# A change to a kernel

A Trainium2 kernel in Tile for eight cores. Each change is traced through the code before it is run; then its result is given, and at the end why.

## The inputs

From the reference program:

~~~python
kernel_name = 'mk_flamingo_gated_d1_seqx_r2_3557a7'
~~~

The reference program's inputs, by name, type and shape, before any split over the cores:

~~~text
x: bfloat16 [16, 512, 512]
ctx_1024: bfloat16 [16, 512, 512]
g_xattn: bfloat16 [1]
g_ffn: bfloat16 [1]
L0_xattn_Wq: bfloat16 [512, 1024]
L0_xattn_Wk: bfloat16 [512, 1024]
L0_xattn_Wv: bfloat16 [512, 1024]
L0_xattn_Wo: bfloat16 [1024, 512]
L0_ffn_W_r: bfloat16 [512, 512]
L0_ffn_W_k: bfloat16 [512, 512]
L0_ffn_W_v: bfloat16 [512, 512]
L0_ffn_mu_r: bfloat16 [512]
L0_ffn_mu_k: bfloat16 [512]
~~~

## The kernel

This version passes the check below.

~~~python
from concourse import mybir
import concourse.bass as bass
from concourse.libnrt import PhysicalAddress, get_dma_mask_from_physical, logical_to_physical_core_id
F32 = mybir.dt.float32
BF = mybir.dt.bfloat16
I32 = mybir.dt.int32
AF = mybir.ActivationFunctionType
ALU = mybir.AluOpType
B = 2
S = 512
D = 512
H = 16
NP = 8
VW = 66
EPS = 1e-5
CLAMP = 60.0
def input_shard_spec():
    ax = ("core_a", "core_b", "hbm")
    return {"x": (ax, None, None), "ctx_1024": (ax, None, None)}
def kernel(tc, ins, outs):
    nc = tc.nc
    out = outs[0]
    x_d, c_d = ins["x"], ins["ctx_1024"]
    groups = [list(range(8))]
    with (
        tc.sbuf_pool(name="const", bufs=1) as cst,
        tc.sbuf_pool(name="work", bufs=2) as wk,
        tc.sbuf_pool(name="recv", bufs=1) as rp,
        tc.psum_pool(name="ps_s", bufs=2) as ps_s,
        tc.psum_pool(name="ps_m", bufs=2) as ps_m,
        tc.psum_pool(name="ps_o", bufs=1) as ps_o,
        tc.psum_pool(name="ps_t", bufs=1) as ps_t,
    ):
        x_sb = [cst.tile([128, 4, D], BF, name=f"x{b}") for b in range(B)]
        c_sb = [wk.tile([128, 4, D], BF, name="raw", bufs=3) for b in range(B)]
        wq = cst.tile([128, 4, 1024], BF, name="wq")
        wk_ = cst.tile([128, 4, 1024], BF, name="wk_")
        wv = cst.tile([128, 4, 1024], BF, name="wv")
        wo = cst.tile([128, 8, D], BF, name="wo")
        wfrT = cst.tile([128, 4, D], BF, name="wfrT")
        wfkT = cst.tile([128, 4, D], BF, name="wfkT")
        wfvT = cst.tile([128, 4, D], BF, name="wfvT")
        def load_act(dst, src, b, lo=0, hi=4):
            nc.sync.dma_start(out=dst[:, lo:hi, :],
                              in_=src[b].rearrange("(t p) d -> p t d", p=128)[:, lo:hi, :])
        def load_w(dst, name, lo=None, hi=None):
            src = ins[name].rearrange("(c p) n -> p c n", p=128)
            if lo is None:
                nc.sync.dma_start(out=dst[:], in_=src)
            else:
                nc.sync.dma_start(out=dst[:, :, lo:hi], in_=src[:, :, lo:hi])
        load_act(c_sb[0], c_d, 0, 0, 2)
        load_act(c_sb[0], c_d, 0, 2, 4)
        load_act(x_sb[0], x_d, 0)
        load_w(wk_, "L0_xattn_Wk", 0, 512)
        load_w(wq, "L0_xattn_Wq", 0, 512)
        load_w(wv, "L0_xattn_Wv", 0, 512)
        load_w(wk_, "L0_xattn_Wk", 512, 1024)
        load_w(wq, "L0_xattn_Wq", 512, 1024)
        load_w(wv, "L0_xattn_Wv", 512, 1024)
        mu = cst.tile([128, 2, 4], BF, name="mu")
        g_raw = cst.tile([128, 2], BF, name="g_raw")
        wfk = wk.tile([128, 4, D], BF, name="raw", bufs=3)
        load_w(wfk, "L0_ffn_W_k")
        load_act(c_sb[1], c_d, 1)
        load_act(x_sb[1], x_d, 1)
        load_w(wo, "L0_xattn_Wo")
        nc.sync.dma_start(out=mu[:, 0, :], in_=ins["L0_ffn_mu_r"].rearrange("(c p) -> p c", p=128))
        nc.sync.dma_start(out=mu[:, 1, :], in_=ins["L0_ffn_mu_k"].rearrange("(c p) -> p c", p=128))
        nc.sync.dma_start(out=g_raw[:, 0:1], in_=ins["g_xattn"][:].partition_broadcast(128))
        nc.sync.dma_start(out=g_raw[:, 1:2], in_=ins["g_ffn"][:].partition_broadcast(128))
        wfr = wk.tile([128, 4, D], BF, name="raw", bufs=3)
        load_w(wfr, "L0_ffn_W_r")
        wfv = wk.tile([128, 4, D], BF, name="raw", bufs=3)
        load_w(wfv, "L0_ffn_W_v")
        ident = cst.tile([128, 128], BF, name="ident")
        nc.gpsimd.memset(ident[:], 1.0)
        nc.gpsimd.affine_select(ident[:], ident[:], [[-1, 128]], ALU.is_equal, 0.0,
                                base=0, channel_multiplier=1)
        vaug = [cst.tile([128, 4, H, VW], BF, name=f"vaug{b}") for b in range(B)]
        nc.gpsimd.memset(vaug[0][:, :, :, 64:66], 1.0)
        band = cst.tile([128, 2, 384], BF, name="band")
        nc.gpsimd.memset(band[:], 8.0 * CLAMP)
        for lo, sgn in ((0, -1), (256, 1)):
            blk = band[:, :, lo:lo + 128]
            nc.gpsimd.affine_select(blk, blk, [[0, 2], [sgn, 128]], ALU.is_ge, -16384.0,
                                    base=0, channel_multiplier=-sgn)
        nc.gpsimd.memset(vaug[1][:, :, :, 64:66], 1.0)
        every = [rp.tile([128, 7, D], BF, name=f"every{i}") for i in range(4)]
        for e in every:
            nc.gpsimd.memset(e[:].rearrange("p r d -> p (r d)").bitcast(F32), 0.0)
        muf = cst.tile([128, 2, 4], F32, name="muf")
        mub = cst.tile([128, 4, 128], BF, name="mub")
        gt = cst.tile([128, 2], F32, name="gt")
        rcs = cst.tile([128, 32, 4], F32, name="rcs")
        def small_consts():
            nc.vector.tensor_copy(muf[:], mu[:])
            nc.gpsimd.tensor_copy(mub[:], mu[:, 1, :].unsqueeze(2).to_broadcast([128, 4, 128]))
            nc.scalar.activation(gt[:], g_raw[:], AF.Tanh)
            nc.vector.tensor_scalar(gt[:, 1:2], gt[:, 1:2], 0.5, None, ALU.mult)
        def rstd_of(eng, var, n):
            v = wk.tile([128, n], F32, name=f"nv{n}")
            eng.tensor_scalar(v[:], var, EPS, None, ALU.add)
            y = wk.tile([128, n], F32, name=f"ny{n}", bufs=4)
            yi = y[:].bitcast(I32)
            eng.tensor_scalar(yi, v[:].bitcast(I32), -0.5, float(0x5F3759DF), ALU.mult, ALU.add)
            q = wk.tile([128, n], F32, name=f"nq{n}")
            for _ in range(2):
                eng.tensor_tensor(q[:], y[:], y[:], ALU.mult)
                eng.tensor_tensor(q[:], q[:], v[:], ALU.mult)
                eng.tensor_scalar(q[:], q[:], -0.5, 1.5, ALU.mult, ALU.add)
                eng.tensor_tensor(y[:], y[:], q[:], ALU.mult)
            return y
        def transpose_block(dst, src, on_act=False):
            pt = ps_t.tile([128, 512], BF, name="pt")
            for c in range(4):
                nc.tensor.transpose(pt[:, c * 128:(c + 1) * 128], src[:, c * 128:(c + 1) * 128], ident[:])
            res = pt[:, 0:512].rearrange("p (c t) -> p c t", c=4)
            if on_act:
                nc.scalar.activation(dst, res, AF.Copy)
            else:
                nc.vector.tensor_copy(dst, res)
        def stats(mv, src):
            st = wk.tile([128, 6], F32, name="st")
            nc.vector.bn_stats(st[:], src)
            nc.vector.bn_aggr(mv, st[:])
        cT = [None] * B
        xnT = [None] * B
        def prep_c(b, ts, on_act):
            if cT[b] is None:
                cT[b] = wk.tile([128, 4, S], BF, name="cT")
            for t in ts:
                transpose_block(cT[b][:, :, t * 128:(t + 1) * 128], c_sb[b][:, t, :], on_act)
        mv4 = {}
        def prep_x_stats(b, eng):
            mv = wk.tile([128, 4, 2], F32, name="mv4")
            for t in range(4):
                stats(mv[:, t, :], x_sb[b][:, t, :])
            mv4[b] = (mv, rstd_of(eng, mv[:, :, 1], 4))
        def prep_x(b, ts):
            if xnT[b] is None:
                xnT[b] = wk.tile([128, 4, S], BF, name="xnT")
            mv, rs = mv4[b]
            for t in ts:
                xn = wk.tile([128, D], BF, name="xn", bufs=2)
                nc.vector.tensor_scalar(xn[:], x_sb[b][:, t, :], mv[:, t, 0:1], rs[:, t:t + 1],
                                        ALU.subtract, ALU.mult)
                transpose_block(xnT[b][:, :, t * 128:(t + 1) * 128], xn[:], on_act=t % 2 == 1)
        def transpose_weight(raw, dst):
            for t in range(4):
                transpose_block(dst[:, :, t * 128:(t + 1) * 128], raw[:, t, :], on_act=t % 2 == 1)
        def proj_v(b, t, n):
            pm = ps_m.tile([128, 512], F32, name="pm")
            for c in range(4):
                nc.tensor.matmul(pm[:], lhsT=cT[b][:, c, t * 128:(t + 1) * 128],
                                 rhs=wv[:, c, n * 512:(n + 1) * 512], start=c == 0, stop=c == 3)
            nc.scalar.activation(vaug[b][:, t, n * 8:(n + 1) * 8, 0:64],
                                 pm[:].rearrange("p (h d) -> p h d", h=8), AF.Copy)
        kT, qT = {}, {}
        def proj(dst, nm, w, src, b, p):
            pm = ps_m.tile([128, 512], F32, name="pm")
            for c in range(4):
                nc.tensor.matmul(pm[:], lhsT=w[:, c, p * 128:(p + 1) * 128], rhs=src[b][:, c, :],
                                 start=c == 0, stop=c == 3)
            t = wk.tile([128, S], BF, name=nm, bufs=12)
            nc.scalar.activation(t[:], pm[:], AF.Copy)
            dst[b, p] = t
        def proj_k(b, p):
            proj(kT, "kT", wk_, cT, b, p)
        def proj_q(b, p):
            proj(qT, "qT", wq, xnT, b, p)
        def kblocks(i):
            return [j for j in (i - 1, i, i + 1) if 0 <= j < 4]
        def scores(b, i, p):
            js = kblocks(i)
            w = 128 * len(js)
            k, q = kT[b, p], qT[b, p]
            sp = ps_s.tile([128, 2, 512], F32, name="sp")
            for n, j in enumerate(js):
                for h in range(2):
                    nc.tensor.matmul(sp[:, h, n * 128:(n + 1) * 128],
                                     lhsT=k[64 * h:64 * h + 64, j * 128:(j + 1) * 128],
                                     rhs=q[64 * h:64 * h + 64, i * 128:(i + 1) * 128], start=True, stop=True)
            sc = wk.tile([128, 2, 384], F32, name="sc", bufs=3)
            off = 128 if i == 0 else 0
            nc.vector.scalar_tensor_tensor(sc[:, :, 0:w], sp[:, :, 0:w], -8.0 * CLAMP,
                                           band[:, :, off:off + w], ALU.max, ALU.min)
            return sc
        def expo(b, i, p, sc):
            w = 128 * len(kblocks(i))
            PT = wk.tile([128, 2, 384], BF, name="PT", bufs=4)
            nc.scalar.activation(PT[:, :, 0:w], sc[:, :, 0:w], AF.Exp, scale=0.125)
            return PT
        ons, pos, ots = {}, {}, {}
        def attend(b, i, p, PT):
            js = kblocks(i)
            r = b * 4 + i
            if p == 0:
                ons[r] = wk.tile([128, 1024], BF, name="on", bufs=2)
            if p % 2 == 0:
                pos[r] = ps_o.tile([128, 4, 65], F32, name="po")
            po = pos[r]
            for h in range(2):
                for n, j in enumerate(js):
                    nc.tensor.matmul(po[:, 2 * (p % 2) + h, :], lhsT=PT[:, h, n * 128:(n + 1) * 128],
                                     rhs=vaug[b][:, j, 2 * p + h, 0:65],
                                     start=n == 0, stop=n == len(js) - 1)
            if p % 2:
                rc = rcs[:, r * 4 + p // 2, :].unsqueeze(2)
                nc.vector.reciprocal(rc, po[:, :, 64:65])
                g = p // 2
                nc.vector.tensor_tensor(ons[r][:, g * 256:(g + 1) * 256].rearrange("p (h d) -> p h d", h=4),
                                        po[:, :, 0:64], rc.to_broadcast([128, 4, 64]), ALU.mult)
        def flip_on(r, half):
            if half == 0:
                ots[r] = wk.tile([128, 8, 128], BF, name="ot", bufs=2)
            transpose_block(ots[r][:, 4 * half:4 * half + 4, :], ons[r][:, 512 * half:512 * half + 512])
        x1s = {}
        x2T = {}
        mixed, kss, sgs = {}, {}, {}
        def out_proj(b, t):
            r = b * 4 + t
            pm = ps_m.tile([128, 512], F32, name="pm")
            for p in range(NP):
                nc.tensor.matmul(pm[:], lhsT=ots[r][:, p, :], rhs=wo[:, p, :],
                                 start=p == 0, stop=p == NP - 1)
            pms[r] = pm
        pms, xns = {}, {}
        def norm2(b, t):
            r = b * 4 + t
            x1 = wk.tile([128, D], F32, name="x1", bufs=3)
            nc.vector.scalar_tensor_tensor(x1[:], pms.pop(r)[:], gt[:, 0:1], x_sb[b][:, t, :], ALU.mult, ALU.add)
            x1s[r] = x1
            st = wk.tile([128, 6], F32, name="st")
            nc.vector.bn_stats(st[:], x1[:])
            mv = wk.tile([128, 2], F32, name="mv1", bufs=4)
            nc.vector.bn_aggr(mv[:], st[:])
            rs = rstd_of(nc.gpsimd, mv[:, 1:2], 1)
            nb = wk.tile([128, 1], F32, name="nb", bufs=4)
            nc.gpsimd.tensor_tensor(nb[:], mv[:, 0:1], rs[:], ALU.mult)
            nc.gpsimd.tensor_scalar(nb[:], nb[:], -1.0, None, ALU.mult)
            xns[r] = (rs, nb)
        def apply2(b, t):
            r = b * 4 + t
            rs, nb = xns[r]
            xn = wk.tile([128, D], BF, name="xn", bufs=2)
            nc.scalar.activation(xn[:], x1s[r][:], AF.Identity, bias=nb[:], scale=rs[:])
            xns[r] = xn
        def turn(b, t):
            r = b * 4 + t
            x2 = wk.tile([128, 4, 130], BF, name="x2T", bufs=3)
            if t == 0:
                nc.gpsimd.memset(x2[:, :, 0:2], 0.0)
            else:
                nc.gpsimd.tensor_copy(x2[:, :, 0:2], x2T[r - 1][:, :, 128:130])
            transpose_block(x2[:, :, 2:130], xns.pop(r)[:], on_act=True)
            x2T[r] = x2
        def mix(b, t):
            r = b * 4 + t
            cur = x2T[r][:, :, 2:130]
            prv = x2T[r][:, :, 1:129]
            df = wk.tile([128, 4, 128], BF, name="df", bufs=2)
            nc.vector.tensor_tensor(df[:], cur, prv, ALU.subtract)
            xr = wk.tile([128, 4, 128], BF, name="xr", bufs=2)
            xk = wk.tile([128, 4, 128], BF, name="xk", bufs=2)
            nc.vector.tensor_tensor(xk[:], df[:], mub[:], ALU.mult)
            nc.vector.tensor_tensor(xk[:], xk[:], prv, ALU.add)
            for c in range(4):
                nc.gpsimd.tensor_scalar(xr[:, c, :], df[:, c, :], muf[:, 0, c:c + 1], None, ALU.mult)
            nc.gpsimd.tensor_tensor(xr[:], xr[:], prv, ALU.add)
            mixed[r] = (xr, xk)
        def ffn_k(b, t):
            xr, xk = mixed[b * 4 + t]
            pk = ps_m.tile([128, 512], F32, name="pm")
            for n in range(4):
                for c in range(4):
                    nc.tensor.matmul(pk[:, n * 128:(n + 1) * 128], lhsT=wfkT[:, c, n * 128:(n + 1) * 128],
                                     rhs=xk[:, c, :], start=c == 0, stop=c == 3)
            ka = wk.tile([128, 512], F32, name="ka", bufs=1)
            nc.scalar.activation(ka[:], pk[:], AF.Relu)
            ks = wk.tile([128, 512], BF, name="ks")
            nc.scalar.activation(ks[:], ka[:], AF.Square)
            kss[b * 4 + t] = ks
        def ffn_r(b, t):
            xr, xk = mixed[b * 4 + t]
            pr = ps_m.tile([128, 512], F32, name="pm")
            for c in range(4):
                nc.tensor.matmul(pr[:], lhsT=xr[:, c, :], rhs=wfrT[:, c, :], start=c == 0, stop=c == 3)
            sg = wk.tile([128, D], F32, name="sg")
            nc.scalar.activation(sg[:], pr[:], AF.Tanh, scale=0.5)
            sgs[b * 4 + t] = sg
        def ffn_v(b, t):
            ks = kss.pop(b * 4 + t)
            pv = ps_m.tile([128, 512], F32, name="pm")
            for c in range(4):
                nc.tensor.matmul(pv[:], lhsT=ks[:, c * 128:(c + 1) * 128], rhs=wfvT[:, c, :], start=c == 0, stop=c == 3)
            pms[b * 4 + t] = pv
        def finish(b, t):
            sg, pv = sgs.pop(b * 4 + t), pms.pop(b * 4 + t)
            nc.vector.scalar_tensor_tensor(sg[:], sg[:], 1.0, pv[:], ALU.add, ALU.mult)
            y = wk.tile([128, D], BF, name="y")
            nc.vector.scalar_tensor_tensor(y[:], sg[:], gt[:, 1:2], x1s[b * 4 + t][:], ALU.mult, ALU.add)
            return y
        outv = out.rearrange("(r b) s d -> b s r d", r=8)
        def gather(cc, b, t, y):
            rows = slice(t * 128, (t + 1) * 128)
            nc.sync.dma_start(out=outv[b, rows, 0, :], in_=y[:])
            for arm in tc.SwitchCoreId([mybir.EngineType.Pool], n=256):
                first = arm.logical - arm.logical % 8
                phys = [logical_to_physical_core_id(first + r, arm.node_id_4, trn_type="TRN2") for r in range(8)]
                masks = [get_dma_mask_from_physical(p, phys[0]) for p in phys]
                r = arm.logical % 8
                if r:
                    to = PhysicalAddress.from_phys(phys[0])
                    cc.remote_dma(every[t][:, r - 1, :], y[:], remote_sem=cc.sems[t], pid=to.pnc,
                                  routing_id=to.rid, dma_engine_mask=masks[r])
                else:
                    if t == 0:
                        cc.wait_entry_barrier(synchronizes=[e[:] for e in every])
                    inc = sum(bin(m).count("1") for m in masks[1:])
                    cc.wait_inc(cc.sems[t], inc, acquire=[every[t][:]])
            nc.sync.dma_start(out=outv[b, rows, 1:8, :], in_=every[t][:])
        def gathers():
            for b in range(B):
                with tc.collective(replica_groups=groups, shared_outs=[e[:] for e in every], sems=4,
                                   stream=f"post{b}") as cc:
                    for t in range(4):
                        yield
                        gather(cc, b, t, finish(b, t))
            yield
        gath = gathers()
        next(gath)
        NU = 64
        units = [(r // 4, r % 4, p) for r in range(8) for p in range(NP)]
        A, Z = {}, {}
        def put(where, n, *fs):
            where.setdefault(n, []).extend(fs)
        L = lambda f, *a: (lambda: f(*a))
        for p in range(1, NP):
            put(Z, p - 1, L(proj_k, 0, p), L(proj_q, 0, p))
        put(Z, 0, L(proj_v, 0, 0, 0))
        put(Z, 1, L(proj_v, 0, 1, 0))
        put(Z, 3, L(proj_v, 0, 0, 1))
        put(Z, 4, L(proj_v, 0, 1, 1))
        put(Z, 5, small_consts, L(prep_x_stats, 1, nc.gpsimd))
        for k, f in enumerate((L(proj_v, 0, 2, 0), L(prep_c, 1, (0, 1), True), L(prep_x, 1, (0,)),
                               L(proj_v, 0, 2, 1), L(prep_c, 1, (2, 3), True), L(transpose_weight, wfk, wfkT),
                               L(proj_v, 0, 3, 0), L(transpose_weight, wfr, wfrT), L(proj_v, 0, 3, 1),
                               L(transpose_weight, wfv, wfvT), L(prep_x, 1, (1,)), L(prep_x, 1, (2,)),
                               L(prep_x, 1, (3,)))):
            put(Z, 7 + k, f)
        for p in range(NP):
            put(Z, 21 + 2 * p, L(proj_k, 1, p))
            put(Z, 22 + 2 * p, L(proj_q, 1, p))
        put(Z, 31, L(proj_v, 1, 0, 0))
        put(Z, 32, L(proj_v, 1, 1, 0))
        put(Z, 36, L(proj_v, 1, 0, 1))
        put(Z, 37, L(proj_v, 1, 1, 1))
        put(Z, 39, L(proj_v, 1, 2, 0))
        put(Z, 41, L(proj_v, 1, 2, 1))
        put(Z, 46, L(proj_v, 1, 3, 0))
        put(Z, 48, L(proj_v, 1, 3, 1))
        for r in range(8):
            b, t = r // 4, r % 4
            n = 8 * r
            for off, f in ((6, L(flip_on, r, 0)), (10, L(flip_on, r, 1)), (11, L(out_proj, b, t)),
                           (12, L(norm2, b, t)), (13, L(apply2, b, t)), (14, L(turn, b, t)),
                           (15, L(mix, b, t)), (16, L(ffn_k, b, t)), (17, L(ffn_r, b, t)),
                           (18, L(ffn_v, b, t)), (19, lambda: next(gath))):
                put(A, n + off, f)
        E = mybir.EngineType
        with tc.manual_schedule(engines={E.PE, E.Activation, E.DVE, E.Pool}):
            prep_c(0, range(4), True)
            prep_x_stats(0, nc.vector)
            proj_k(0, 0)
            prep_x(0, range(4))
            proj_q(0, 0)
            scs, PTs = {}, {}
            for n in range(max(A) + 1):
                if 1 <= n <= NU:
                    PTs[n - 1] = expo(*units[n - 1], scs.pop(n - 1))
                if n < NU:
                    scs[n] = scores(*units[n])
                for f in A.get(n, ()):
                    f()
                if 2 <= n < NU + 2:
                    attend(*units[n - 2], PTs.pop(n - 2))
                for f in Z.get(n, ()):
                    f()
~~~

## The check

Each version is built for the chip and then run in the instruction-level simulator with its race detector on. The run must end, and the outputs must be finite and agree with the reference within bounds. A version can fail by a data race, a semaphore race, a deadlock, NaN or inf, wrong values, a read of memory that it has not written, or a refusal by the build. The simulator fills memory that was never written with NaN and refuses most reads of bytes that still belong to an earlier tile. Tile gives a tile its slot at its first write; tiles of one tag take their slots in the order in which the code first writes them, while other ready work may be reordered; a deadlock over slots is found when the kernel is built. The race detector takes semaphore waits and drains, with what follows from them, as order. Queue order serves between TensorE's matmuls and transposes, except in the row-tile case below; on another engine it does not order a compute instruction's write after an earlier compute instruction's read, whatever the distance. It also counts as data races, when nothing orders them, two engines on one PSUM bank and 32-partition quadrant, reads included; two matmuls from different row tiles of one tiling mode into one bank and quadrant; and two Pool instructions in which different Q7 cores both read or both write the same 16 partitions, the cores being counted from each operand's start partition. A wait on an engine's compute instruction covers its earlier compute instructions. Most reads of SBUF or PSUM bytes last written under another tensor's name are refused, padding included.

## Change 1, to the kernel above

~~~diff
--- before.py
+++ after.py
@@ -51,7 +51,8 @@
                 nc.sync.dma_start(out=dst[:, :, lo:hi], in_=src[:, :, lo:hi])
         load_act(c_sb[0], c_d, 0, 0, 2)
         load_act(c_sb[0], c_d, 0, 2, 4)
-        load_act(x_sb[0], x_d, 0)
+        load_act(x_sb[0], x_d, 0, 0, 2)
+        load_act(x_sb[0], x_d, 0, 2, 4)
         load_w(wk_, "L0_xattn_Wk", 0, 512)
         load_w(wq, "L0_xattn_Wq", 0, 512)
         load_w(wv, "L0_xattn_Wv", 0, 512)
@@ -89,28 +90,28 @@
         every = [rp.tile([128, 7, D], BF, name=f"every{i}") for i in range(4)]
         for e in every:
             nc.gpsimd.memset(e[:].rearrange("p r d -> p (r d)").bitcast(F32), 0.0)
-        muf = cst.tile([128, 2, 4], F32, name="muf")
-        mub = cst.tile([128, 4, 128], BF, name="mub")
+        mub = cst.tile([128, 2, 4, 128], BF, name="mub")
         gt = cst.tile([128, 2], F32, name="gt")
         rcs = cst.tile([128, 32, 4], F32, name="rcs")
         def small_consts():
-            nc.vector.tensor_copy(muf[:], mu[:])
-            nc.gpsimd.tensor_copy(mub[:], mu[:, 1, :].unsqueeze(2).to_broadcast([128, 4, 128]))
+            nc.gpsimd.tensor_copy(mub[:], mu[:].unsqueeze(3).to_broadcast([128, 2, 4, 128]))
             nc.scalar.activation(gt[:], g_raw[:], AF.Tanh)
             nc.vector.tensor_scalar(gt[:, 1:2], gt[:, 1:2], 0.5, None, ALU.mult)
-        def rstd_of(eng, var, n):
-            v = wk.tile([128, n], F32, name=f"nv{n}")
-            eng.tensor_scalar(v[:], var, EPS, None, ALU.add)
+        def rstd_guess(var, n):
+            v = wk.tile([128, n], F32, name=f"nv{n}", bufs=3)
+            nc.vector.tensor_scalar(v[:], var, EPS, None, ALU.add)
             y = wk.tile([128, n], F32, name=f"ny{n}", bufs=4)
-            yi = y[:].bitcast(I32)
-            eng.tensor_scalar(yi, v[:].bitcast(I32), -0.5, float(0x5F3759DF), ALU.mult, ALU.add)
+            nc.vector.tensor_scalar(y[:].bitcast(I32), v[:].bitcast(I32), -0.5, float(0x5F3759DF), ALU.mult, ALU.add)
+            return v, y
+        def rstd_step(v, y, n):
             q = wk.tile([128, n], F32, name=f"nq{n}")
-            for _ in range(2):
-                eng.tensor_tensor(q[:], y[:], y[:], ALU.mult)
-                eng.tensor_tensor(q[:], q[:], v[:], ALU.mult)
-                eng.tensor_scalar(q[:], q[:], -0.5, 1.5, ALU.mult, ALU.add)
-                eng.tensor_tensor(y[:], y[:], q[:], ALU.mult)
-            return y
+            if n == 1:
+                nc.vector.scalar_tensor_tensor(q[:], y[:], y[:], v[:], ALU.mult, ALU.mult)
+            else:
+                nc.vector.tensor_tensor(q[:], y[:], y[:], ALU.mult)
+                nc.vector.tensor_tensor(q[:], q[:], v[:], ALU.mult)
+            nc.vector.tensor_scalar(q[:], q[:], -0.5, 1.5, ALU.mult, ALU.add)
+            nc.vector.tensor_tensor(y[:], y[:], q[:], ALU.mult)
         def transpose_block(dst, src, on_act=False):
             pt = ps_t.tile([128, 512], BF, name="pt")
             for c in range(4):
@@ -126,29 +127,48 @@
             nc.vector.bn_aggr(mv, st[:])
         cT = [None] * B
         xnT = [None] * B
-        def prep_c(b, ts, on_act):
+        def flip_many(dst, srcs, pt, act, dve):
+            for k, src in enumerate(srcs):
+                for c in range(4):
+                    o = k * 512 + c * 128
+                    nc.tensor.transpose(pt[:, o:o + 128], src[:, c * 128:(c + 1) * 128], ident[:])
+            res = pt.rearrange("p (t c q) -> p t c q", t=len(srcs), c=4)
+            out = dst.rearrange("p c (t q) -> p t c q", t=len(srcs))
+            for t in range(len(srcs)):
+                if t < act:
+                    nc.scalar.activation(out[:, t], res[:, t], AF.Copy)
+                else:
+                    nc.vector.tensor_copy(out[:, t], res[:, t])
+        def flip_pair(dst, srcs, act):
+            pt = ps_m.tile([128, 512], F32, name="pm")[:].bitcast(BF)
+            flip_many(dst, srcs, pt, act, 2 - act)
+        def prep_c(b, t):
             if cT[b] is None:
                 cT[b] = wk.tile([128, 4, S], BF, name="cT")
+            flip_pair(cT[b][:, :, t * 128:t * 128 + 256], [c_sb[b][:, t + k, :] for k in range(2)], 2)
+        mv4 = {}
+        def prep_x_stats(b, ts):
+            if b not in mv4:
+                mv4[b] = wk.tile([128, 4, 2], F32, name="mv4")
             for t in ts:
-                transpose_block(cT[b][:, :, t * 128:(t + 1) * 128], c_sb[b][:, t, :], on_act)
-        mv4 = {}
-        def prep_x_stats(b, eng):
-            mv = wk.tile([128, 4, 2], F32, name="mv4")
-            for t in range(4):
-                stats(mv[:, t, :], x_sb[b][:, t, :])
-            mv4[b] = (mv, rstd_of(eng, mv[:, :, 1], 4))
-        def prep_x(b, ts):
+                stats(mv4[b][:, t, :], x_sb[b][:, t, :])
+        def prep_x_rstd(b):
+            mv = mv4[b]
+            v, y = rstd_guess(mv[:, :, 1], 4)
+            rstd_step(v, y, 4)
+            rstd_step(v, y, 4)
+            mv4[b] = (mv, y)
+        def prep_x(b, t, act=1):
             if xnT[b] is None:
                 xnT[b] = wk.tile([128, 4, S], BF, name="xnT")
             mv, rs = mv4[b]
-            for t in ts:
-                xn = wk.tile([128, D], BF, name="xn", bufs=2)
-                nc.vector.tensor_scalar(xn[:], x_sb[b][:, t, :], mv[:, t, 0:1], rs[:, t:t + 1],
+            xn = wk.tile([128, 2, D], BF, name="xn2")
+            for k in range(2):
+                nc.vector.tensor_scalar(xn[:, k, :], x_sb[b][:, t + k, :], mv[:, t + k, 0:1], rs[:, t + k:t + k + 1],
                                         ALU.subtract, ALU.mult)
-                transpose_block(xnT[b][:, :, t * 128:(t + 1) * 128], xn[:], on_act=t % 2 == 1)
-        def transpose_weight(raw, dst):
-            for t in range(4):
-                transpose_block(dst[:, :, t * 128:(t + 1) * 128], raw[:, t, :], on_act=t % 2 == 1)
+            flip_pair(xnT[b][:, :, t * 128:t * 128 + 256], [xn[:, k, :] for k in range(2)], act)
+        def transpose_weight(raw, dst, t):
+            flip_pair(dst[:, :, t * 128:t * 128 + 256], [raw[:, t + k, :] for k in range(2)], 1)
         def proj_v(b, t, n):
             pm = ps_m.tile([128, 512], F32, name="pm")
             for c in range(4):
@@ -235,11 +255,20 @@
             nc.vector.bn_stats(st[:], x1[:])
             mv = wk.tile([128, 2], F32, name="mv1", bufs=4)
             nc.vector.bn_aggr(mv[:], st[:])
-            rs = rstd_of(nc.gpsimd, mv[:, 1:2], 1)
+            xns[r] = mv
+        def norm2b(b, t):
+            r = b * 4 + t
+            mv = xns[r]
+            v, y = rstd_guess(mv[:, 1:2], 1)
+            rstd_step(v, y, 1)
+            xns[r] = (mv, v, y)
+        def norm2c(b, t):
+            r = b * 4 + t
+            mv, v, y = xns[r]
+            rstd_step(v, y, 1)
             nb = wk.tile([128, 1], F32, name="nb", bufs=4)
-            nc.gpsimd.tensor_tensor(nb[:], mv[:, 0:1], rs[:], ALU.mult)
-            nc.gpsimd.tensor_scalar(nb[:], nb[:], -1.0, None, ALU.mult)
-            xns[r] = (rs, nb)
+            nc.vector.scalar_tensor_tensor(nb[:], mv[:, 0:1], -1.0, y[:], ALU.mult, ALU.mult)
+            xns[r] = (y, nb)
         def apply2(b, t):
             r = b * 4 + t
             rs, nb = xns[r]
@@ -252,7 +281,7 @@
             if t == 0:
                 nc.gpsimd.memset(x2[:, :, 0:2], 0.0)
             else:
-                nc.gpsimd.tensor_copy(x2[:, :, 0:2], x2T[r - 1][:, :, 128:130])
+                nc.vector.tensor_copy(x2[:, :, 0:2], x2T[r - 1][:, :, 128:130])
             transpose_block(x2[:, :, 2:130], xns.pop(r)[:], on_act=True)
             x2T[r] = x2
         def mix(b, t):
@@ -263,10 +292,9 @@
             nc.vector.tensor_tensor(df[:], cur, prv, ALU.subtract)
             xr = wk.tile([128, 4, 128], BF, name="xr", bufs=2)
             xk = wk.tile([128, 4, 128], BF, name="xk", bufs=2)
-            nc.vector.tensor_tensor(xk[:], df[:], mub[:], ALU.mult)
+            nc.vector.tensor_tensor(xk[:], df[:], mub[:, 1], ALU.mult)
             nc.vector.tensor_tensor(xk[:], xk[:], prv, ALU.add)
-            for c in range(4):
-                nc.gpsimd.tensor_scalar(xr[:, c, :], df[:, c, :], muf[:, 0, c:c + 1], None, ALU.mult)
+            nc.gpsimd.tensor_tensor(xr[:], df[:], mub[:, 0], ALU.mult)
             nc.gpsimd.tensor_tensor(xr[:], xr[:], prv, ALU.add)
             mixed[r] = (xr, xk)
         def ffn_k(b, t):
@@ -322,10 +350,12 @@
             nc.sync.dma_start(out=outv[b, rows, 1:8, :], in_=every[t][:])
         def gathers():
             for b in range(B):
+                yield
                 with tc.collective(replica_groups=groups, shared_outs=[e[:] for e in every], sems=4,
                                    stream=f"post{b}") as cc:
                     for t in range(4):
-                        yield
+                        if t:
+                            yield
                         gather(cc, b, t, finish(b, t))
             yield
         gath = gathers()
@@ -337,18 +367,23 @@
             where.setdefault(n, []).extend(fs)
         L = lambda f, *a: (lambda: f(*a))
         for p in range(1, NP):
-            put(Z, p - 1, L(proj_k, 0, p), L(proj_q, 0, p))
+            put(Z, p - 1, L(proj_q, 0, p))
+        for p in range(4, NP):
+            put(Z, p - 2, L(proj_k, 0, p))
         put(Z, 0, L(proj_v, 0, 0, 0))
         put(Z, 1, L(proj_v, 0, 1, 0))
-        put(Z, 3, L(proj_v, 0, 0, 1))
-        put(Z, 4, L(proj_v, 0, 1, 1))
-        put(Z, 5, small_consts, L(prep_x_stats, 1, nc.gpsimd))
-        for k, f in enumerate((L(proj_v, 0, 2, 0), L(prep_c, 1, (0, 1), True), L(prep_x, 1, (0,)),
-                               L(proj_v, 0, 2, 1), L(prep_c, 1, (2, 3), True), L(transpose_weight, wfk, wfkT),
-                               L(proj_v, 0, 3, 0), L(transpose_weight, wfr, wfrT), L(proj_v, 0, 3, 1),
-                               L(transpose_weight, wfv, wfvT), L(prep_x, 1, (1,)), L(prep_x, 1, (2,)),
-                               L(prep_x, 1, (3,)))):
+        put(Z, 4, L(proj_v, 0, 0, 1))
+        put(Z, 5, L(proj_v, 0, 1, 1))
+        put(A, 4, L(prep_x_stats, 1, (0, 1)))
+        put(A, 5, L(prep_x_stats, 1, (2, 3)))
+        put(A, 6, small_consts, L(prep_x_rstd, 1))
+        for k, f in enumerate((L(proj_v, 0, 2, 0), L(prep_c, 1, 0), L(prep_x, 1, 0), L(proj_v, 0, 2, 1),
+                               L(prep_c, 1, 2), L(transpose_weight, wfk, wfkT, 0), L(proj_v, 0, 3, 0),
+                               L(transpose_weight, wfk, wfkT, 2), L(proj_v, 0, 3, 1),
+                               L(transpose_weight, wfr, wfrT, 0), L(transpose_weight, wfr, wfrT, 2),
+                               L(transpose_weight, wfv, wfvT, 0), L(prep_x, 1, 2))):
             put(Z, 7 + k, f)
+        put(A, 17, L(transpose_weight, wfv, wfvT, 2))
         for p in range(NP):
             put(Z, 21 + 2 * p, L(proj_k, 1, p))
             put(Z, 22 + 2 * p, L(proj_q, 1, p))
@@ -362,18 +397,25 @@
         put(Z, 48, L(proj_v, 1, 3, 1))
         for r in range(8):
             b, t = r // 4, r % 4
-            n = 8 * r
-            for off, f in ((6, L(flip_on, r, 0)), (10, L(flip_on, r, 1)), (11, L(out_proj, b, t)),
-                           (12, L(norm2, b, t)), (13, L(apply2, b, t)), (14, L(turn, b, t)),
-                           (15, L(mix, b, t)), (16, L(ffn_k, b, t)), (17, L(ffn_r, b, t)),
-                           (18, L(ffn_v, b, t)), (19, lambda: next(gath))):
-                put(A, n + off, f)
+            for w, off, f in ((A, 6, L(flip_on, r, 0)), (A, 10, L(flip_on, r, 1)), (A, 11, L(out_proj, b, t)),
+                              (A, 12, L(norm2, b, t)), (A, 13, L(norm2b, b, t)), (A, 14, L(norm2c, b, t)),
+                              (A, 15, L(apply2, b, t)), (Z, 15, L(turn, b, t)),
+                              (A, 16, L(mix, b, t)), (Z, 17, L(ffn_k, b, t)), (A, 18, L(ffn_r, b, t)),
+                              (A, 19, L(ffn_v, b, t)), (A, 20, lambda: next(gath))):
+                put(w, 8 * r + off, f)
         E = mybir.EngineType
         with tc.manual_schedule(engines={E.PE, E.Activation, E.DVE, E.Pool}):
-            prep_c(0, range(4), True)
-            prep_x_stats(0, nc.vector)
-            proj_k(0, 0)
-            prep_x(0, range(4))
+            cT[0] = wk.tile([128, 4, S], BF, name="cT")
+            pt = ps_s.tile([128, 2, 512], F32, name="sp")[:].rearrange("p a b -> p (a b)").bitcast(BF)
+            for t in (0, 2):
+                flip_many(cT[0][:, :, t * 128:t * 128 + 256], [c_sb[0][:, t + k, :] for k in range(2)],
+                          pt[:, t * 512:t * 512 + 1024], 2, 0)
+            prep_x_stats(0, range(4))
+            prep_x_rstd(0)
+            for p in range(4):
+                proj_k(0, p)
+            prep_x(0, 0)
+            prep_x(0, 2)
             proj_q(0, 0)
             scs, PTs = {}, {}
             for n in range(max(A) + 1):
~~~

### Trace

1. Hunks in order.
- The `x_sb[0]` load splits into two DMAs.
- `muf` goes, and `mub` becomes [128,2,4,128] BF.
- `rstd_of` splits into `rstd_guess`/`rstd_step`, all on VectorE; `nv{n}` gets three slots.
- New `flip_many`/`flip_pair` put eight transposes into one `pm` bank viewed as BF, evacuated by ACT and DVE.
- `prep_c`, `prep_x` and `transpose_weight` move from tag `pt` to tag `pm`; `xn2` is new.
- `norm2` splits into `norm2`, `norm2b`, `norm2c`.
- The halo copy in `turn` goes to VectorE; `mix` uses `mub[:, 0]` and `mub[:, 1]`.
- `gathers` yields before entering the collective.
- The timetable changes: `ffn_v` moves from offset 18 to 19, the finishing `next(gath)` from 19 to 20, and `out_proj` stays at 11.
- The prologue transposes into an `sp` tile.

2. x load. `dst[:, lo:hi, :]` with (0,2) and (2,4) covers all four blocks of `x_sb[0]`. Every byte still has a writer before `stats`.

3. `mub`. `mu[:].unsqueeze(3).to_broadcast([128, 2, 4, 128])` reads both DMA-written halves; plane 0 is mu_r, plane 1 mu_k. `small_consts` runs at A6, while `mix` first runs at A16. No reader of `muf` remains.

4. Norm arithmetic. For n == 1, `scalar_tensor_tensor(q, y, y[:], v, mult, mult)` gives y·y·v with a [128,1] F32 pointer scalar. `nb` is mean·(-1)·y. `xns[r]` holds mv at 12, (mv, v, y) at 13, (y, nb) at 14, xn after A15, and is popped in Z15. A runs before Z, so each form meets its reader. The values match the earlier ones.

5. `flip_many` shapes. `pm` is 512 F32 = 2048 bytes = 1024 BF. Offsets o run 0, 128, ..., 896, all even, with unit-step runs of 128, so the paired 2-byte transpose writes described by the Trainium skill's PSUM page land at their own addresses. `res[:, t]` and `out[:, t]` are both [128,4,128]. In the prologue `sp` gives 2048 BF; slices 0:1024 and 1024:2048 are one bank each.

6. Do ACT and DVE, both reading one `pm` bank in `flip_pair(..., 1)`, collide? The PSUM page counts read against read as a collision. Both reads are on one tile, and Tile serializes a same-bank pair of two engines within a tensor. That closes it.

7. SBUF total, with 32-byte padding.
- const: x 8192, wq/wk_/wv 24576, wo 8192, wf*T 12288, mu and g_raw 64, ident 256, vaug 16896, band 1536, mub 2048, gt 32, rcs 512 = 74592.
- recv: 4 × 7168 = 28672.
- work: raw 12288, nv 192, ny 256, nq 128, st 64, cT 8192, mv4 64, xn2 4096, xnT 8192, kT and qT 24576, sc 9216, PT 6144, on 4096, ot 4096, x1 6144, mv1 128, nb 128, xn 2048, x2T 3168, df/xr/xk 6144, ka 2048, ks 2048, sg 4096, y 2048 = 109600.
- Sum 212864, against 224 − 16 = 208 KiB = 212992. It fits by 128 bytes if nothing else is reserved; the limit is stated only as about 208 KiB, so a small risk remains. PSUM is 4+2+1+1 = 8 banks.

8. `gathers`. The priming `next` stops at the first `yield`. Call one enters the collective and does t=0, then stops at `if t: yield`. Calls two to four do t=1..3; the fourth leaves the collective and stops at b=1's `yield`. Eight calls match r=0..7, at n = 8r+20.

9. Tag `pm` has two slots (`ps_m`, bufs=2). Which tiles outlive their own step? `out_proj` writes one at 8r+11, read only by `norm2` at 8r+12. `ffn_v` writes one at 8r+19, read only by `finish` at 8r+20. Since 8(r+1)+11 = 8r+19, both are written in the same step. In the old timetable `ffn_v` was at 18 and `finish` came at 19 ahead of the next `out_proj`, so one slot at most was carried over.

10. n = 19 by hand. The A list holds `ffn_v(0,0)`, then `out_proj(0,1)`. The first takes one `pm` slot, the second the other. No later A entry at 19 reads either. After A, `pms[0]` and `pms[1]` occupy both slots. `attend` uses `po`.

11. Z at 19. The enumerated tuple has 13 entries from `7 + k`, so k=12, `prep_x(1, 2)`, falls on 19. It calls `flip_pair`, whose `ps_m.tile([128, 512], F32, name="pm")` is a third tile. Its first transpose must wait for a slot. The slots are freed by `finish(0,0)` (DVE, `pv[:]`) or `norm2(0,1)` (DVE, `pms.pop(r)[:]`), both in A at n=20.

12. Can DVE reach those reads? All this lies in `tc.manual_schedule(engines={E.PE, E.Activation, E.DVE, E.Pool})`, whose name and list point to code order on these engines; its body is not printed. `flip_pair(..., act=1)` issues `nc.vector.tensor_copy(out[:, 1], res[:, 1])` on DVE before anything of n=20. That copy needs the transposes, the transposes need the slot, and the slot needs a DVE read behind the copy. This is a cycle. PE closes it again: `scores(20)` stands behind the transposes, and its DVE `scalar_tensor_tensor` stands before `finish`.

13. Could the third tile go first? Tiles of one tag are first written in code order, so `flip_pair`'s tile comes after `ffn_v` and `out_proj`. Only moving `finish` or `norm2` ahead of the copy would free a slot, which a code-ordered DVE does not do.

14. A middle trip. n = 27: `ffn_v(0,1)` and `out_proj(0,2)` hold both slots, and Z27 is `proj_k(1, 3)` (21 + 2·3), again a `pm`. PE blocks before `scores(28)`, so DVE's `sc` of 28 blocks ahead of `finish(0,1)`. The clash recurs. At the last such step, n = 75, Z is empty, so that one would drain.

15. Other holds. At n=11 only `out_proj(0,0)` is held while Z11 `prep_c(1, 2)` takes the second slot, evacuated by ACT within the step; this moves. At n=17, A's `transpose_weight(wfv, wfvT, 2)` and Z's two `pm` users are each evacuated in the step.

16. Weighing. The arithmetic, shapes and collective order hold; the SBUF total is tight. The expected failure is the slot cycle at n = 19: two `pm` slots carried into n = 20 while a third `pm` tile is written in between. Under code order it is certain on every run, and it should be found when the kernel is built. The doubt left is whether the scheduler may move the DVE reads forward.

Verdict before the run: it deadlocks (chance of passing: 9 in 100).

### Result

The version was refused by the build.

~~~text
ValueError: Not enough space for pool "recv" with 28 kb per partition, max_allocated=0 in MemoryType.SB. There was 27.96875 kb per partition left
Pool allocated at kernel.py:35
~~~

## Trying a fix

The message says that pool "recv" needs 28 kb, its four `every` tiles of 7168 bytes, and finds 27.96875 kb: 32 bytes short. Step 7 set its sum of 212864 against 212992, but the message leaves only 212832: 74592 for const, 109600 for work and 28640 left. The change adds `xn2`, a wider `mub` and a third slot for both `nv` tags, and together they cross that limit. At least 32 bytes must go. The third `nv` slot is the cheapest: each `v` is last read by `norm2c`, one step after its write and eight before the next, so two slots serve and 64 bytes return. Behind this lies the slot cycle of steps 9 to 12; `finish` at offset 19, ahead of the next `out_proj`, keeps one `pm` slot free for the Z list.

~~~diff
--- before.py
+++ after.py
@@ -99,5 +99,5 @@
             nc.vector.tensor_scalar(gt[:, 1:2], gt[:, 1:2], 0.5, None, ALU.mult)
         def rstd_guess(var, n):
-            v = wk.tile([128, n], F32, name=f"nv{n}", bufs=3)
+            v = wk.tile([128, n], F32, name=f"nv{n}")
             nc.vector.tensor_scalar(v[:], var, EPS, None, ALU.add)
             y = wk.tile([128, n], F32, name=f"ny{n}", bufs=4)
@@ -402,5 +402,5 @@
                               (A, 15, L(apply2, b, t)), (Z, 15, L(turn, b, t)),
                               (A, 16, L(mix, b, t)), (Z, 17, L(ffn_k, b, t)), (A, 18, L(ffn_r, b, t)),
-                              (A, 19, L(ffn_v, b, t)), (A, 20, lambda: next(gath))):
+                              (A, 19, L(ffn_v, b, t)), (A, 19, lambda: next(gath))):
                 put(w, 8 * r + off, f)
         E = mybir.EngineType
~~~

The work pool shrinks by 64 bytes, so 28.03125 kb stand against the 28 kb needed, with 32 bytes to spare. At n = 19 the list becomes `ffn_v`, `finish`, `out_proj`, so only the last holds a `pm` slot when `prep_x(1, 2)` asks for one; n = 27 and n = 35 follow suit. The remaining risk is a third fault in the new views, or space taken by something outside the printed pools. Chance of passing: 80 in 100.

The patched version passed the check.

The run confirms that the patched pools fit and that no later check objects; it was not run on a chip. The patch cures the shortage. The offset hunk was not tested alone, and it gives up the step between `ffn_v` and `finish`. "each `v` is last read by `norm2c`" is false for `nv4`, read last in `prep_x_rstd`, and "eight before the next" should be seven. `mv1`, with `bufs=4`, could give up a slot instead.

## Why change 1 failed

The deciding rule comes from the build: all slots of all SBUF pools that are open together, padded, must fit in what it has left. The Trainium skill's SBUF page gives about 208 KiB, and no printed line shows where the last 160 bytes go.

Before the change the same count gives 207712, so 5120 bytes were spare. The change adds 4096 for `xn2`, a net 992 for `mub` without `muf`, and 64 for the `nv` slots: 5152 in all.

On a chip. The build refuses this version, so no program exists and nothing reaches a chip.

The trace in hindsight. Step 7 went wrong at "It fits by 128 bytes if nothing else is reserved". Its sum recounts correctly, but an approximate ceiling was taken as exact. A change that leaves 128 bytes of such a limit deserved more than "a small risk".

Steps 9 to 13 find a slot cycle on `pm` at n = 19. The build stopped on space first, so no run tested it. It is likely if `manual_schedule` keeps code order, which no printed body shows. The patched version does not have it: `next(gath)` at offset 19 stands between `ffn_v` and the next `out_proj`, so `finish` frees a slot. Its passing does not prove that the cycle would have been refused.

Step 14 is also off. The last step with both `ffn_v` and `out_proj` is n = 67, not 75, where no `out_proj` remains. Z67 is empty.

To carry over. When a change adds tiles or `bufs` to pools already near the SBUF limit, compare the padded growth with the old slack, and count a margin of a few hundred bytes under an approximate limit as undecided: 128 bytes under 208 KiB was refused here, and 192 bytes passed.
